# A change to a kernel

A Trainium2 kernel in raw Bass. Each change is traced through the code before it is run; then its result is given, and at the end why.

## The inputs

From the reference program:

~~~python
kernel_name = 'mk_gnn_resnorm_d4_gnn_r64_9af2a5'
~~~

The reference program's inputs, by name, type and shape:

~~~text
x: float32 [10000, 512]
src: int32 [2500]
dst: int32 [2500]
edge_attr_20: float32 [2500, 20]
edge_attr_4: float32 [2500, 4]
edge_attr_64: float32 [2500, 64]
edge_weight: float32 [2500]
L0_gnn_W1: float32 [1088, 512]
L0_gnn_b1: float32 [512]
L0_gnn_W2: float32 [512, 512]
L0_gnn_b2: float32 [512]
L0_gnn_W3: float32 [1024, 512]
L0_gnn_b3: float32 [512]
L0_gnn_W4: float32 [512, 512]
L0_gnn_b4: float32 [512]
L0_gnn_gamma: float32 [512]
L0_gnn_beta: float32 [512]
L1_gnn_W_l: float32 [512, 512]
L1_gnn_b_l: float32 [512]
L1_gnn_W_r: float32 [512, 512]
L1_gnn_gamma: float32 [512]
L1_gnn_beta: float32 [512]
L2_gnn_w_in2f_s: float32 [128, 32]
L2_gnn_w_in2f_v: float32 [128, 32]
L2_gnn_W1: float32 [20, 32]
L2_gnn_b1: float32 [32]
L2_gnn_W2: float32 [32, 192]
L2_gnn_b2: float32 [192]
L2_gnn_w_f2o1_s: float32 [64, 128]
L2_gnn_w_f2o1_v: float32 [64, 128]
L2_gnn_w_f2o2_s: float32 [128, 128]
L2_gnn_w_f2o2_v: float32 [128, 128]
L3_gnn_W: float32 [512, 1536]
~~~

## The kernel

This version passes the check below. Parts that the changes do not touch are left out, as marked.

~~~python
from contextlib import ExitStack, contextmanager
import numpy as np
import concourse.bass as bass
from concourse import mybir
F32 = mybir.dt.float32
I32 = mybir.dt.int32
ALU = mybir.AluOpType
ACT = mybir.ActivationFunctionType
AX_X = mybir.AxisListType.X
P = 128
N = 10000
D = 512
KB = D // P
E = 2500
EDGE_TILES = -(-E // P)
LAST_START = E - P
OVERLAP = (EDGE_TILES - 1) * P - LAST_START
ROWS = 10240
NODE_TILES = ROWS // P
USED_TILES = -(-N // P)
LAST_VALID_TILE = N // P
GROUP = 4
COUNT = 16
GROUPS = EDGE_TILES // GROUP
# ... lines 25 to 27 left out
HEADS = 8
HD = D // HEADS
ATT = D + HEADS
LN_EPS = 1e-5
# ... lines 32 to 38 stand in the diff
ACT_SET = "natural_log_exp_and_others"
MISH_ONE = 10.0
class Shared:
    pass
def at_rows(index_column):
    return bass.IndirectOffsetOnAxis(ap=index_column, axis=0)
def message_phase(nc, k):
    k.sum0 = nc.dram_tensor("sum0_counted", [ROWS, D + COUNT], F32).ap()
    with phase(nc, "m_") as (sb, ps, sem), ExitStack() as ctx:
# ... lines 48 to 51 left out
        bias = sb("bias", [P, 2, KB])
# ... lines 53 to 66 left out
        PARTS, FILLS = 4, 10
        COUNTS = (3, 3, 2, 2, 3, 3, 0, 0)
        row_i = sb("row_i", [P, E], I32)
        col_f = sb("col_f", [P, 2, EDGE_TILES])
        repeated, unique_f = sb("repeated", [P, 2, EDGE_TILES]), sb("unique_f", [P, 2, EDGE_TILES])
        counted = sb("counted", [P, E // PARTS])
# ... lines 73 to 86 left out
        const_done, v, src_rows_used, unique_done = sem("const"), sem("setup_v"), sem("src_rows_used"), sem("unique")
        pre_h, act_h, pos_done, h20_done, pre_w = sem("pre_h"), sem("act_h"), sem("pos"), sem("h20"), sem("pre_w")
        w_in, w2_in, w3_in, small_in = sem("w1_in"), sem("w2_in"), sem("w3_in"), sem("small_in")
# ... lines 90 to 103 left out
        CHUNKS = len(chunk)
        STEPS = CHUNKS // GROUPS
# ... lines 106 to 109 left out
        def _(sp):
            sp.dma_start(k.index[:, 0, :], k.src_cols).then_inc(cols_in, 16)
            sp.dma_start(k.index[:, 1, :], k.dst_cols).then_inc(cols_in, 16)
            sp.dma_start(w1[:, :, :], k.L0_W1[0:2 * D, :].rearrange("(c p) n -> p c n", p=P)).then_inc(w_in, 16)
            sp.dma_start(w1a[:, :], k.L0_W1[2 * D:2 * D + EDGE64, :]).then_inc(w_in, 16)
# ... lines 115 to 340 left out
        def _(dve):
# ... lines 342 to 377 left out
            def count(n):
                t, part = n // PARTS, n % PARTS
# ... lines 380 to 460 left out
        def sem(name):
            sems.append(nc.alloc_semaphore(prefix + name))
            return sems[-1]
# ... lines 464 to 467 left out
def row_scale(pool, k, var, mean, tmp, rstd, shift, done, base, norms=1):
    factor, add = (1.0, LN_EPS) if norms == 1 else (1.0 + LN_EPS + LN_EPS ** 2, LN_EPS ** 3)
# ... lines 470 to 477 left out
def dense_phase(nc, k):
    k.p = nc.dram_tensor("p_rows", [ROWS + 16, D], F32).ap()
    k.state = nc.dram_tensor("state", [ROWS, STATE], F32).ap()
    k.update = nc.dram_tensor("update", [ROWS, D], F32).ap()
    with phase(nc, "d_") as (sb, ps, sem), ExitStack() as ctx:
# ... lines 483 to 488 left out
        stats, mv, small = two("stats", (P, 2, 6)), two("mv", (P, 2, 2)), two("small", (P, 2, 4))
# ... lines 490 to 498 left out
        o_done, xb_done, y_done, st_done, mv_done, sc_done, yn_done, xbeta_done, yg_done, zz_done = (
# ... lines 500 to 504 left out
        wr_in, w4_in, rows_in, filled, tables_set = (
# ... lines 506 to 521 left out
        def rows(table, i):
# ... lines 523 to 607 left out
        def _(act):
# ... lines 609 to 620 left out
            def normalise_y(i, b):
# ... lines 622 to 624 left out
                nc.scalar.activation(yn[b][:, :], y[b][:, :], ACT.Identity, bias=small[b][:, 0, 2:3],
                                     scale=small[b][:, 0, 1:2]).then_inc(yn_done, 1)
            def u_turned_out(i, b):
# ... lines 628 to 630 left out
                nc.scalar.activation(uT[b][:, :, :], p_uT[:, :].rearrange("p (c n) -> p c n", c=KB), ACT.Copy,
                                     scale=-2.0).then_inc(uT_done, 1)
# ... lines 633 to 643 left out
            def normalise_x1(i, b):
# ... lines 645 to 648 left out
                nc.scalar.activation(x1[b][:, :], zz[b][:, :], ACT.Identity, bias=small[b][:, 1, 2:3],
                                     scale=small[b][:, 1, 1:2]).then_inc(x1_done, 1)
# ... lines 651 to 759 left out
def aggregate_phase(nc, k):
    with phase(nc, "a_") as (sb, ps, sem), ExitStack() as ctx:
        T, LINKS = EDGE_TILES, EDGE_TILES // 2
# ... lines 763 to 766 left out
        gamma, beta, bl, mean, var, tmp = (sb(n, [P, D])[:, :] for n in ("gamma", "beta", "bl", "mean", "var", "tmp"))
        rows_i = sb("rows_i", [P, E], I32)
        cross = sb("cross", [P, LINKS, P])
        SCRATCH = 5
        equal = k.dst_rows_sb[:, T - SCRATCH:T, :].rearrange("p t d -> p (t d)")
        col_f, one_f, out_f, seen, twin = (
            sb("col_f", [P, 2, T]), sb("one_f", [P, 2, T]), sb("out_f", [P, T]), sb("seen", [P, T]), sb("twin", [P, LINKS]))
# ... lines 774 to 781 left out
        w_in, rows_in, turned, turned_out, a_done, s_out, scattered = (
            sem(n) for n in ("w_in", "rows_in", "turned", "turned_out", "done", "s_out", "scattered"))
# ... lines 784 to 795 left out
        def _(pool):
# ... lines 797 to 806 left out
            for g in range(LINKS):
# ... lines 808 to 813 left out
                for t in (2 * g, 2 * g + 1):
                    pool.indirect_dma_start(k.p[:, :], at_rows(link[:, t:t + 1]), tile_sum[:, t, :], None,
                                            compute_op=ALU.add).then_inc(scattered, 16)
# ... lines 817 to 857 left out
        def _(act):
# ... lines 859 to 880 left out
            nc.scalar.activation(tmp, mean, ACT.Square).then_inc(mean_sq, 1)
# ... lines 882 to 884 left out
            nc.scalar.activation(var, var, ACT.Exp, scale=-0.5).then_inc(dev_done, 1)
        @block.vector
        def _(dve):
# ... lines 888 to 895 left out
            def ready(ins):
                setup[0] += 1
                ins.then_inc(cols, 1)
                dve.wait_ge(cols, setup[0])
# ... lines 900 to 904 left out
            for g in range(LINKS):
                mask = nc.vector.tensor_scalar(cross[:, g, :], rows_i[:, 2 * g * P:(2 * g + 1) * P],
                                               col_f[:, 1, 2 * g + 1:2 * g + 2], None, ALU.is_equal)
                if g < LINKS - 1:
                    mask.then_inc(cross_done, 1)
            ready(mask)
            dve.sem_inc(dst_used, 1)
            ready(nc.vector.tensor_reduce(twin[:, :], cross[:, :, :], AX_X, ALU.max))
# ... lines 913 to 915 left out
            wide = lambda col: col.rearrange("p (g a) -> p g a", a=1)
            ready(nc.vector.tensor_scalar(odd(out_f[:, :]), odd(away), float(N), None, ALU.is_ge))
            ready(nc.vector.tensor_tensor(wide(twin[:, :]), wide(twin[:, :]), odd(out_f[:, :]), ALU.max))
            ready(nc.vector.tensor_scalar(odd(out_f[:, :]), odd(col_f[:, 1, :]), other_row[:, 0:1], -1.0, ALU.subtract,
                                          ALU.mult))
            ready(nc.vector.tensor_tensor(odd(out_f[:, :]), odd(out_f[:, :]), wide(twin[:, :]), ALU.mult))
# ... lines 922 to 930 stand in the diff
            nc.vector.tensor_copy(k.unique[:, 1, :], out_f[:, :]).then_inc(firsts, 1)
            for t in range(T):
# ... lines 933 to 943 left out
            step(nc.vector.tensor_scalar(mean, p_sum[:, :], 1.0 / N, None, ALU.mult))
# ... lines 945 to 954 left out
def tail_buffers(nc, k):
    k.tail = ExitStack()
    sb = lambda name, shape: k.tail.enter_context(nc.sbuf_tensor("pair_" + name, shape, F32, side="right"))
    sem = lambda name: k.tail.enter_context(nc.semaphore("pair_" + name))
# ... lines 959 to 961 left out
        some(ROW_BUFS, n, [P, 2]) for n in ("total", "neg", "ss", "rstd", "shift"))
# ... lines 963 to 965 left out
    k.pair_p_in, k.pair_gone, k.pair_filled, k.pair_added = (
        [sem(f"{n}{i}") for i in range(ROW_BUFS)] for n in ("p_in", "gone", "filled", "added"))
    k.quotient, k.quotient_steps, k.quotient_done = sb("quotient", [P, D]), sem("quotient_steps"), sem("quotient")
    k.pair_x1_in = [sem(f"x1_in{i}") for i in range(2)]
    k.pair_scaled, k.pair_shifted, k.pair_leaky, k.pair_y, k.pair_ready, k.tile_squared, k.tile_sc, k.tile_out = (
        sem(n) for n in ("scaled", "shifted", "leaky", "y", "ready", "squared", "sc", "out"))
# ... lines 972 to 976 left out
def reciprocal_deviation(nc, k, act, var, neg_mean, rstd, shift, done, base, norms=1, over=1):
    n = var.shape[-1]
    col = 0 if norms == 1 else 1
    nc.scalar.activation(rstd, var, ACT.Ln, bias=k.eps[:, col:col + 1], scale=norm_factors(norms)[0] / over
                         ).then_inc(done, 1)
    act.wait_ge(done, base + 1)
    nc.scalar.activation(rstd, rstd, ACT.Exp, scale=-0.5).then_inc(done, 1)
    act.wait_ge(done, base + 2)
    for i in range(n):
# ... lines 986 to 998 stand in the diff
    assert done == 2 * PAIRS
    return tiles
def rows_of_pair(table, j):
    return table[j * 2 * P:(j + 1) * 2 * P, :].rearrange("(p a) d -> p a d", a=2)
def pair_load_p(nc, k, sp, j):
    if j >= ROW_BUFS:
        sp.wait_ge(k.pair_gone[j % ROW_BUFS], 16 * (j // ROW_BUFS))
    sp.dma_start(k.pair_rows[j % ROW_BUFS][:, :, :], rows_of_pair(k.p, j)).then_inc(k.pair_p_in[j % ROW_BUFS], 16)
def filled_times(j):
# ... lines 1008 to 1017 stand in the diff
    b = j % ROW_BUFS
    pool.wait_ge(k.pair_filled[b], 16 * filled_times(j))
    nc.gpsimd.dma_start(k.pair_rows[b][:, :, :], rows_of_pair(k.p, j), accum_op=ALU.add).then_inc(k.pair_added[b], 16)
# ... lines 1021 to 1024 left out
def pair_store(nc, k, sp, j):
    sp.wait_ge(k.tile_out, 2 * (j + 1))
    sp.dma_start(rows_of_pair(k.out, j), k.pair_rows[j % ROW_BUFS][:, :, :]).then_inc(k.pair_gone[j % ROW_BUFS], 16)
def pair_leaky(nc, k, dve, j):
    b = j % ROW_BUFS
    a = k.pair_rows[b][:, :, :]
    wide = lambda row: row[:, :].rearrange("p (a d) -> p a d", a=1).to_broadcast([P, 2, D])
# ... lines 1032 to 1035 left out
    nc.vector.tensor_tensor(a, a, wide(k.bn_scale), ALU.mult).then_inc(k.pair_scaled, 1)
    dve.wait_ge(k.pair_scaled, j + 1)
    if j < PLAIN:
        nc.vector.tensor_tensor(a, a, wide(k.bn_shift), ALU.add).then_inc(k.pair_shifted, 1)
# ... lines 1040 to 1042 left out
def pair_means(nc, k, dve, j):
# ... lines 1044 to 1046 left out
    for s in range(2):
        row = k.pair_rows[b][:, s, :]
        nc.vector.scalar_tensor_tensor(out=row, in0=k.pair_x1[j % 2][:, s, :], scalar=2.0, in1=row, op0=ALU.mult,
                                       op1=ALU.add, accum_out=k.pair_total[b][:, s:s + 1]).then_inc(k.pair_y, 1)
# ... lines 1051 to 1053 left out
def tile_normalise(nc, k, act, u):
    j, s = u // 2, u % 2
    b, one = j % ROW_BUFS, slice(s, s + 1)
    row, neg = k.pair_rows[b][:, s, :], k.pair_neg[b][:, one]
# ... lines 1058 to 1063 left out
    nc.scalar.activation(row, row, ACT.Identity, bias=k.pair_shift[b][:, one], scale=k.pair_rstd[b][:, one]
                         ).then_inc(k.tile_out, 1)
def edge_rows_phase(nc, k):
    tail_buffers(nc, k)
    with phase(nc, "e_") as (sb, ps, sem), ExitStack() as ctx:
        T = EDGE_TILES
        ws, wv = sb("ws", [P, F]), sb("wv", [P, F])
        other = [sb(f"other{i}", [P, D]) for i in range(4)]
        a, y = ([sb(f"{n}{i}", [P, 2, D]) for i in range(2)] for n in ("a", "y"))
        featT = [sb(f"featT{i}", [P, D]) for i in range(2)]
        total, neg, squares, rstd, shift = (
            [sb(f"{n}{i}", [P, 2]) for i in range(2)] for n in ("total", "neg", "squares", "rstd", "shift"))
        scratch = [sb(f"scratch{i}", [P, D]) for i in range(2)]
        edge, part, sumT = ([sb(f"{n}{i}", [P, w]) for i in range(2)]
                            for n, w in (("edge", 8 * F), ("part", 3 * F), ("sumT", 2 * P)))
        update = [sb(f"update{i}", [P, D]) for i in range(4)]
# ... lines 1080 to 1086 stand in the diff
        turned, turned_out, feat, s_part, v_part, dot, edge_done, s_done, s_out, u_done, u_out = (
            sem(n) for n in ("turned", "turned_out", "feat", "s_part", "v_part", "dot", "edge", "s_done", "s_out",
                             "u_done", "u_out"))
        scattered, cleared, o1v_in, o2_scaled, o1_turned, o1_out, o12_done, o12_out = (
            sem(n) for n in ("scat", "cleared", "o1v_in", "o2_scaled", "o1_turned", "o1_out", "o12", "o12_out"))
        def rows_of(u):
            return (k.dst_rows_sb, k.src_rows_sb)[u % 2][:, u // 2, :]
        def x1_of(u):
            return other[u % 4][:, :] if u % 2 == 0 else rows_of(u)
        block = ctx.enter_context(nc.Block())
        @block.sync
        def _(sp):
            sp.dma_start(ws[:, :], k.L2_ws).then_inc(w_in, 16)
            sp.dma_start(wv[:, :], k.L2_wv).then_inc(w_in, 16)
# ... lines 1101 to 1103 left out
            sp.dma_start(w_s[0:2 * F, :], k.L2_o1s).then_inc(w_in, 16)
            sp.dma_start(k.o2s[:, :], k.L2_o2s).then_inc(o1v_in, 16)
            for j in range(PLAIN):
# ... lines 1107 to 1122 stand in the diff
            def scatter(t):
                pool.wait_ge(u_out, t + 1)
                if t:
                    pool.wait_ge(scattered, 16 * t)
                pool.indirect_dma_start(k.update[:, :], at_rows(k.unique[:, 0, t:t + 1]), update[t % 4][:, :], None,
                                        compute_op=ALU.add).then_inc(scattered, 16)
# ... lines 1129 to 1144 left out
        def _(dve):
            wide = lambda row: row[:, :].rearrange("p (a d) -> p a d", a=1).to_broadcast([P, 2, D])
            def norm(t):
                b = t % 2
                if t >= 2:
# ... lines 1150 to 1161 stand in the diff
                dve.wait_ge(leaky, t + 1)
                if t >= 2:
                    dve.wait_ge(x2_done, 2 * t - 2)
                for s in range(2):
                    u = 2 * t + s
                    if s == 0:
                        dve.wait_ge(other_in[u % 4], 16 * (u // 4 + 1))
                    nc.vector.scalar_tensor_tensor(out=y[b][:, s, :], in0=x1_of(u), scalar=2.0, in1=a[b][:, s, :],
                                                   op0=ALU.mult, op1=ALU.add, accum_out=total[b][:, s:s + 1]
                                                   ).then_inc(y_done, 1)
                dve.wait_ge(y_done, 2 * t + 2)
                nc.vector.tensor_scalar(neg[b][:, :], total[b][:, :], -1.0 / D, None, ALU.mult).then_inc(ready, 1)
            def message(t):
# ... lines 1175 to 1182 left out
                nc.vector.tensor_tensor(e4[:, :, 0, :], s.to_broadcast([P, 4, F]), a4[:, 0:4, :], ALU.mult
                                        ).then_inc(s_part, 1)
                nc.vector.tensor_tensor(e4[:, 1:4, 1, :], v, a4[:, 7:8, :].to_broadcast([P, 3, F]), ALU.mult
# ... lines 1186 to 1188 left out
                nc.vector.tensor_tensor(part[b][:, :].rearrange("p (c f) -> p c f", c=3), v, a4[:, 4:7, :], ALU.mult
                                        ).then_inc(dot, 1)
                dve.wait_ge(dot, t + 1)
                nc.vector.tensor_reduce(e4[:, 0, 1, :], part[b][:, :].rearrange("p (c f) -> p f c", c=3), AX_X,
                                        ALU.add).then_inc(edge_done, 1)
# ... lines 1194 to 1213 stand in the diff
                b = t % 2
                act.wait_ge(ready, t + 1)
                if t:
                    act.wait_ge(squared, 2 * t)
                for s in range(2):
                    nc.scalar.activation(scratch[s][:, :], y[b][:, s, :], ACT.Square, bias=neg[b][:, s:s + 1],
                                         accum_out=squares[b][:, s:s + 1]).then_inc(squared, 1)
                act.wait_ge(squared, 2 * t + 2)
                reciprocal_deviation(nc, k, act, squares[b][:, :], neg[b], rstd[b][:, :], shift[b], sc, 4 * t, over=D)
                for s in range(2):
                    nc.scalar.activation(rows_of(2 * t + s), y[b][:, s, :], ACT.Identity, bias=shift[b][:, s:s + 1],
                                         scale=rstd[b][:, s:s + 1]).then_inc(x2_done, 1)
# ... lines 1226 to 1230 left out
            def sum_out(t):
# ... lines 1232 to 1234 left out
                nc.scalar.activation(sumT[t % 2][:, :], p_S[t % 2][:, 0:2 * P], ACT.Copy, scale=(2 * F) ** -0.5
                                     ).then_inc(s_out, 1)
            def update_out(t):
# ... lines 1238 to 1243 stand in the diff
            nc.scalar.activation(o1vT[:, :], p_U[0][:, 0:P], ACT.Copy).then_inc(o1_out, 1)
            act.wait_ge(o12_done, 1)
            nc.scalar.activation(w_low[0:2 * F, :], p_U[1][0:2 * F, 0:B], ACT.Copy).then_inc(o12_out, 1)
# ... lines 1247 to 1258 left out
        def _(pe):
# ... lines 1260 to 1303 left out
            pe.wait_ge(w_in, 48)
# ... lines 1305 to 1319 left out
def values_phase(nc, k):
    with phase(nc, "f_") as (sb, ps, sem), ExitStack() as ctx:
        T, ROWS_AHEAD, STEPS = EDGE_TILES, 4, EDGE_TILES + 4
# ... lines 1323 to 1325 left out
        total, neg, squares, rstd, shift = (
# ... lines 1327 to 1337 left out
        new, part = sb("new", [P, STATE]), sb("part", [P, HEADS, HD + 1])
        fall, factor = sb("fall", [P, 2, HEADS]), sb("factor", [P, 2, HEADS])
# ... lines 1340 to 1342 left out
        rows_in = [sem(f"rows_in{i}") for i in range(ROWS_AHEAD)]
        turned, turned_out, logs_done, pos_done, ssp_done, ssp_turned, ssp_out, second_done, second_out, y_done = (
            sem(n) for n in ("turned", "turned_out", "logs", "pos", "ssp", "ssp_turned", "ssp_out", "second",
                             "second_out", "y"))
        ready, squared, sc, x3_done = (sem(n) for n in ("ready", "squared", "sc", "x3"))
        q_done, q_out, k_done, prod_done, aw_done, aw_turned, aw_out, spread_done, away_done, cand_done = (
            sem(n) for n in ("q_done", "q_out", "k_done", "prod", "aw", "aw_turned", "aw_out", "spread", "away",
                             "cand"))
        top_done, less_done, heads_set = (sem(n) for n in ("top", "less", "heads_set"))
# ... lines 1352 to 1367 stand in the diff
            return (k.src_rows_sb, k.dst_rows_sb)[s][:, t, :]
        def state_parts(buf):
            return buf[:, 0:ATT].rearrange("p (h f) -> p h f", h=HEADS)
        block = ctx.enter_context(nc.Block())
        @block.sync
        def _(sp):
            sp.dma_start(k.wqk, k.L3_W[:, 0:2 * D].rearrange("(c p) n -> p c n", p=P)).then_inc(k.wqk_in, 16)
            sp.dma_start(k.wv[:, :, :], k.L3_W[:, 2 * D:3 * D].rearrange("(c p) n -> p c n", p=P)).then_inc(k.wqk_in, 16)
            for j in range(PAIRS):
                if j + 2 < PAIRS:
                    pair_load_x1(nc, k, sp, j + 2)
                if j:
                    pair_store(nc, k, sp, j - 1)
# ... lines 1381 to 1388 stand in the diff
                if t >= ROWS_AHEAD:
                    pool.wait_ge(x3_done, 2 * (t - ROWS_AHEAD) + 2)
                for s in range(2):
                    pool.indirect_dma_start(y[t % ROWS_AHEAD][:, s, :], None, k.update[:, :],
                                            at_rows(k.index[:, s, t:t + 1])).then_inc(rows_in[t % ROWS_AHEAD], 16)
            def gather_state(t):
                if t:
                    pool.wait_ge(gone, 16 * t)
                pool.indirect_dma_start(old[t % 2][:, 0:STATE], None, k.state[:, :],
                                        at_rows(k.index[:, 0, t:t + 1])).then_inc(old_in, 16)
            def scatter_state(t):
# ... lines 1400 to 1405 stand in the diff
            nc.gpsimd.memset(head_rows[0:HEADS, :, :], 0.0).then_inc(heads_set, 1)
            pool.wait_ge(heads_set, 1)
            nc.gpsimd.affine_select(head_rows[0:HEADS, :, :], head_rows[0:HEADS, :, :], pattern=[[1, HEADS], [0, P]],
                                    base=0, channel_multiplier=-1, compare_op=ALU.not_equal, fill=1.0
                                    ).then_inc(heads_set, 1)
            given = HERE[0]
            for step in range(STEPS):
# ... lines 1413 to 1415 left out
                    if t + 1 < T:
                        gather_state(t + 1)
                if step + 2 < T:
                    gather_rows(step + 2)
                if step + 1 < STEPS:
# ... lines 1421 to 1449 stand in the diff
                pe.wait_ge(x3_done, 2 * t + s + 1)
                if t:
# ... lines 1452 to 1473 left out
            def product(out, xT, w, done):
                for c in range(KB):
                    last = nc.tensor.matmul(out[:, :], xT[:, c, :], w[:, c, :], start=(c == 0), stop=(c == KB - 1))
                last.then_inc(done, 1)
# ... lines 1478 to 1488 left out
            def turn_scores(t):
                pe.wait_ge(aw_done, t + 1)
                nc.tensor.transpose(p_k[0:HEADS, 0:P], k.scores[:, t, :], k.ident[:, :]).then_inc(aw_turned, 1)
# ... lines 1492 to 1538 left out
        def _(act):
# ... lines 1540 to 1548 left out
            def logarithms(t):
                act.wait_ge(rows_in[t % ROWS_AHEAD], 32 * (t // ROWS_AHEAD + 1))
                if t:
                    act.wait_ge(ssp_done, t)
                nc.scalar.activation(logs[:, :, :], y[t % ROWS_AHEAD][:, :, 0:B], ACT.Abs).then_inc(logs_done, 1)
                act.wait_ge(logs_done, 3 * t + 1)
                nc.scalar.activation(logs[:, :, :], logs[:, :, :], ACT.Exp, scale=-1.0).then_inc(logs_done, 1)
                act.wait_ge(logs_done, 3 * t + 2)
                nc.scalar.activation(logs[:, :, :], logs[:, :, :], ACT.Ln, bias=1.0).then_inc(logs_done, 1)
# ... lines 1558 to 1567 left out
            def x3_squares(t, s):
                b, u = t % 2, 2 * t + s
                act.wait_ge(ready, t + 1)
# ... lines 1571 to 1574 left out
            def x3_rows(t):
# ... lines 1576 to 1578 left out
                for s in range(2):
                    nc.scalar.activation(rows_of(t, s), y[t % ROWS_AHEAD][:, s, :], ACT.Identity, bias=shift[b][:, s:s + 1],
                                         scale=rstd[b][:, s:s + 1]).then_inc(x3_done, 1)
            def query_out(t):
# ... lines 1583 to 1585 left out
                nc.scalar.activation(q[:, :], p_qv[:, :], ACT.Copy, scale=float(HD) ** -0.5).then_inc(q_out, 1)
            def scores_out(t):
# ... lines 1588 to 1590 left out
                nc.scalar.activation(scoresT[:, :], p_k[0:HEADS, 0:P], ACT.Copy).then_inc(aw_out, 1)
            def away_from(t):
# ... lines 1593 to 1595 left out
                nc.scalar.activation(away[:, :], same, ACT.Copy, bias=-BIG, scale=BIG).then_inc(away_done, 1)
            def weights(t):
# ... lines 1598 to 1600 left out
                nc.scalar.activation(both[:, :, HD], less[:, :], ACT.Exp).then_inc(weighed, 1)
            def state_factors(t):
                act.wait_ge(fall_done, t + 1)
# ... lines 1604 to 1609 stand in the diff
                a, b, c, d, e = step, step - 1, step - 2, step - 3, step - 4
                early, between = (TILES[step] + 2) // 3, (TILES[step] + 1) // 3
                late = HERE[step - 1] if step else 0
# ... lines 1613 to 1633 left out
                if 0 <= d < T:
                    weights(d)
                if 0 <= b < T:
# ... lines 1637 to 1652 stand in the diff
                dve.wait_ge(logs_done, 3 * t + 3)
                if t:
                    dve.wait_ge(ssp_done, t)
                nc.vector.tensor_scalar(pos[:, :, :], y[t % ROWS_AHEAD][:, :, 0:B], 0.0, None, ALU.max).then_inc(pos_done, 1)
# ... lines 1657 to 1659 left out
                nc.vector.scalar_tensor_tensor(out=ssp[t % 2][:, :, :], in0=logs[:, :, :], scalar=-LOG2, in1=pos[:, :, :],
                                               op0=ALU.add, op1=ALU.add).then_inc(ssp_done, 1)
            def residual(t):
                b, rows = t % 2, y[t % ROWS_AHEAD]
                dve.wait_ge(second_out, t + 1)
                for s in range(2):
                    nc.vector.scalar_tensor_tensor(out=rows[:, s, :], in0=rows[:, s, :], scalar=1.0, in1=rows_of(t, s),
                                                   op0=ALU.mult, op1=ALU.add, accum_out=total[b][:, s:s + 1]
                                                   ).then_inc(y_done, 1)
                dve.wait_ge(y_done, 2 * t + 2)
                if t >= 2:
                    dve.wait_ge(x3_done, 2 * t - 2)
                nc.vector.tensor_scalar(neg[b][:, :], total[b][:, :], -1.0 / D, None, ALU.mult).then_inc(ready, 1)
            def scores(t):
# ... lines 1674 to 1679 left out
                nc.vector.tensor_reduce(k.scores[:, t, :], prod[:, :].rearrange("p (h f) -> p h f", h=HEADS), AX_X,
                                        ALU.add).then_inc(aw_done, 1)
            def tile_maximum(t):
# ... lines 1683 to 1687 left out
                nc.vector.tensor_tensor(cand[:, :, :], p_S[:, :, :].rearrange("p a (h e) -> p (a h) e", h=HEADS // 2),
                                        away[:, :].rearrange("p (a e) -> p a e", a=1).to_broadcast([P, HEADS, P]),
                                        ALU.add).then_inc(cand_done, 1)
# ... lines 1691 to 1706 left out
            def new_maximum(t):
# ... lines 1708 to 1715 left out
                nc.vector.tensor_tensor(fall[:, :, :], buf[:, ATT:STATE + HEADS].rearrange("p (a h) -> p a h", a=2),
                                        top.rearrange("p (a h) -> p a h", a=1).to_broadcast([P, 2, HEADS]),
                                        ALU.subtract).then_inc(fall_done, 1)
            def merge(t):
                wide = lambda i: factor[:, i, :].rearrange("p (h a) -> p h a", a=1).to_broadcast([P, HEADS, HD + 1])
                dve.wait_ge(factors, t + 1)
                dve.wait_ge(s_done, t + 1)
                nc.vector.tensor_tensor(state_parts(new), state_parts(old[t % 2]), wide(0), ALU.mult
                                        ).then_inc(scaled, 1)
                if t:
                    dve.wait_ge(merged, t)
                nc.vector.tensor_tensor(
                    part[:, :, :].rearrange("p (a h) f -> p a h f", a=2),
                    p_S[:, :, 0:ATT // 2].rearrange("p a (h f) -> p a h f", h=HEADS // 2),
                    wide(1).rearrange("p (a h) f -> p a h f", a=2), ALU.mult).then_inc(part_done, 1)
# ... lines 1731 to 1736 stand in the diff
                if 0 <= d < T:
                    scores(d)
                if 0 <= e < T:
                    new_maximum(e)
                    merge(e)
                if HERE[step]:
# ... lines 1743 to 1747 left out
                if HERE[step]:
                    pair_means(nc, k, dve, pair)
                if 0 <= d < T:
# ... lines 1751 to 1790 stand in the diff
PASSED = ["L0_gnn_W1", "L0_gnn_b1", "L0_gnn_W2", "L0_gnn_b2", "L0_gnn_W3", "L0_gnn_b3", "L0_gnn_W4", "L0_gnn_b4",
          "L0_gnn_gamma", "L0_gnn_beta", "L1_gnn_W_l", "L1_gnn_b_l", "L1_gnn_W_r", "L1_gnn_gamma", "L1_gnn_beta",
# ... lines 1793 to 1795 left out
def build(nc, args, out, debug=None):
# ... lines 1797 to 1837 left out
    with ExitStack() as ctx:
        ctx.enter_context(nc.allow_non_contiguous_dma(reason="bias columns and strided weights"))
        sb = lambda name, shape, dt=F32: ctx.enter_context(nc.sbuf_tensor(name, shape, dt))
        sem = lambda name: ctx.enter_context(nc.semaphore(name))
        k.ident, k.ones, k.minus_half = sb("ident", [P, P]), sb("ones", [P, P]), sb("minus_half", [P, 4])
        k.index, k.unique = sb("index", [P, 2, EDGE_TILES], I32), sb("unique", [P, 2, EDGE_TILES], I32)
# ... lines 1844 to 1847 left out
        k.filters = sb("filters", [P, EDGE_TILES, 8, F])
# ... lines 1849 to 1855 left out
        k.bn_scale, k.bn_shift = sb("bn_scale", [P, D]), sb("bn_shift", [P, D])
        k.src_rows_sb, k.dst_rows_sb = sb("src_rows_sb", [P, EDGE_TILES, D]), sb("dst_rows_sb", [P, EDGE_TILES, D])
# ... lines 1858 to 1861 left out
            [sb(f"plain_{n}{i}", [P, w]) for i in range(2)] for n, w in (("stats", 6), ("mv", 2)))
# ... lines 1863 to 1865 left out
        k.plain_p_in, k.plain_x1_in, k.plain_gone = (
            [sem(f"plain_{n}{i}") for i in range(PLAIN_BUFS)] for n in ("p_in", "x1_in", "gone"))
        k.plain_scaled, k.plain_shifted, k.plain_leaky, k.plain_y, k.plain_st, k.plain_mv_done, k.plain_sc, k.plain_out = (
            sem("plain_" + n) for n in ("scaled", "shifted", "leaky", "y_done", "st", "mv_done", "sc", "out"))
# ... lines 1870 to 1906 left out
~~~

## The check

Each version is built for the chip and then run in the instruction-level simulator with its race detector on. The run must end, and the outputs must be finite and agree with the reference within bounds. A version can fail by a data race, a semaphore race, a deadlock, NaN or inf, wrong values, a read of memory that it has not written, or a refusal by the build. The simulator fills memory that was never written with NaN and refuses most reads of bytes that still belong to an earlier tile.

## Change 1, to the kernel above

~~~diff
--- before.py
+++ after.py
@@ -32,7 +32,7 @@
 PLAIN_BUFS = 0
 PAIRS = NODE_TILES // 2
 ROW_BUFS = 4
-PLAIN = 3
+PLAIN = 4
 STATE = ATT + HEADS
 LOG2 = 0.6931471805599453
 BIG = 3.0e38
@@ -922,9 +922,10 @@
             ready(nc.vector.tensor_tensor(odd(away), odd(out_f[:, :]), odd(col_f[:, 1, :]), ALU.add))
             nc.vector.tensor_copy(link[:, :], away).then_inc(linked, 1)
             dve.wait_ge(src_in, 16)
-            ready(nc.vector.memset(seen[:, 0:1], 0.0))
-            for t in range(1, T):
-                ready(nc.vector.tensor_scalar(equal[:, 0:t * P], rows_i[:, 0:t * P], col_f[:, 0, t:t + 1], None,
+            ready(nc.vector.memset(seen[:, T - 1:T], 0.0))
+            for t in range(T - 1):
+                later = min((t + 1) * P, LAST_START)
+                ready(nc.vector.tensor_scalar(equal[:, later:E], rows_i[:, later:E], col_f[:, 0, t:t + 1], None,
                                               ALU.is_equal, ALU.add, accum_out=seen[:, t:t + 1]))
             ready(nc.vector.tensor_scalar(seen[:, :], seen[:, :], float(ROWS), None, ALU.mult))
             ready(nc.vector.tensor_tensor(out_f[:, :], seen[:, :], one_f[:, 0, :], ALU.add))
@@ -986,13 +987,13 @@
         nc.scalar.activation(shift[:, i:i + 1], neg_mean[:, i:i + 1], ACT.Copy, scale=rstd[:, i:i + 1]).then_inc(done, 1)
     act.wait_ge(done, base + 2 + n)
 def plain_plan(steps):
-    plan = [3, 3, 2, 2] + [2 - i % 2 for i in range(steps - 6)] + [1, 2]
+    plan = [2] * (steps - 4) + [0] * 4
     assert sum(plan) == PAIRS
     return plan
 def tile_plan(plan):
     given, done, tiles = 0, 0, []
     for step in range(len(plan) + 1):
-        n = given - done if step < 5 or step == len(plan) else min(given - done, 3)
+        n = given - done if step < 5 or step == len(plan) else min(given - done, 4)
         tiles.append(n)
         done += n
         given += 2 * (plan[step] if step < len(plan) else 0)
@@ -1008,10 +1009,7 @@
     return len([i for i in range(PLAIN, j + 1) if i % ROW_BUFS == j % ROW_BUFS])
 def pair_fill(nc, k, sp, j):
     b = j % ROW_BUFS
-    if j >= ROW_BUFS:
-        sp.wait_ge(k.pair_gone[b], 16 * (j // ROW_BUFS))
-    else:
-        sp.wait_ge(k.quotient_done, 1)
+    sp.wait_ge(k.pair_gone[b], 16 * (j // ROW_BUFS))
     sp.dma_start(k.pair_rows[b][:, :, :], k.quotient[:, :].rearrange("p (a d) -> p a d", a=1).to_broadcast([P, 2, D])
                  ).then_inc(k.pair_filled[b], 16)
 def pair_add_p(nc, k, pool, j):
@@ -1080,7 +1078,7 @@
         o1v, o1vT, o2v = sb("o1v", [P, B]), sb("o1vT", [B, P]), sb("o2v", [B, B])
         w_s, w_low, w_high = (k.pair_scratch[:, i * B:(i + 1) * B] for i in range(3))
         p_T, p_F, p_S, p_U = ([ps(f"p_{n}{i}", [P, D]) for i in range(2)] for n in "TFSU")
-        w_in = sem("w_in")
+        w_in, filled, added = sem("w_in"), [sem(f"filled{i}") for i in range(2)], [sem(f"added{i}") for i in range(2)]
         other_in = [sem(f"other_in{i}") for i in range(4)]
         dst_scaled, src_scaled, shifted, leaky, y_done, ready, squared, sc, x2_done = (
             sem(n) for n in ("dst_scaled", "src_scaled", "shifted", "leaky", "y", "ready", "squared", "sc", "x2"))
@@ -1107,16 +1105,22 @@
                 pair_load_p(nc, k, sp, j)
             for j in range(2):
                 pair_load_x1(nc, k, sp, j)
-            pair_fill(nc, k, sp, PLAIN)
+            sp.wait_ge(k.quotient_done, 1)
+            for t in range(2, T):
+                sp.wait_ge(src_scaled, t - 1)
+                sp.dma_start(other[(2 * t + 1) % 4][:, :], k.quotient[:, :]).then_inc(filled[t % 2], 16)
             sp.wait_ge(scattered, 16 * T)
         @block.gpsimd
         def _(pool):
             def gather(u):
-                if u >= 4:
-                    if u % 2 == 0:
-                        pool.wait_ge(y_done, u - 3)
-                    else:
-                        pool.wait_ge(src_scaled, u // 2 - 1)
+                if u >= 4 and u % 2 == 0:
+                    pool.wait_ge(y_done, u - 3)
+                if u >= 4 and u % 2 == 1:
+                    t = u // 2
+                    pool.wait_ge(filled[t % 2], 16 * (t // 2))
+                    pool.indirect_dma_start(other[u % 4][:, :], None, k.p[:, :], at_rows(k.index[:, 0, t:t + 1]),
+                                            compute_op=ALU.add).then_inc(added[t % 2], 16)
+                    return
                 table, side = (k.x1, 1) if u % 2 == 0 else (k.p, 0)
                 pool.indirect_dma_start(other[u % 4][:, :], None, table[:, :],
                                         at_rows(k.index[:, side, u // 2:u // 2 + 1])).then_inc(other_in[u % 4], 16)
@@ -1150,12 +1154,17 @@
                     dve.wait_ge(y_done, 2 * t - 2)
                 nc.vector.tensor_tensor(a[b][:, 0, :], rows_of(2 * t), k.bn_scale[:, :], ALU.mult).then_inc(dst_scaled, 1)
                 u = 2 * t + 1
-                dve.wait_ge(other_in[u % 4], 16 * (u // 4 + 1))
+                if t < 2:
+                    dve.wait_ge(other_in[u % 4], 16)
+                else:
+                    dve.wait_ge(added[t % 2], 16 * (t // 2))
                 nc.vector.tensor_tensor(a[b][:, 1, :], other[u % 4][:, :], k.bn_scale[:, :], ALU.mult
                                         ).then_inc(src_scaled, 1)
                 dve.wait_ge(dst_scaled, t + 1)
                 dve.wait_ge(src_scaled, t + 1)
-                nc.vector.tensor_tensor(a[b][:, :, :], a[b][:, :, :], wide(k.bn_shift), ALU.add).then_inc(shifted, 1)
+                ends = a[b][:, :, :] if t < 2 else a[b][:, 0:1, :]
+                shift_row = wide(k.bn_shift) if t < 2 else k.bn_shift[:, :].rearrange("p (a d) -> p a d", a=1)
+                nc.vector.tensor_tensor(ends, ends, shift_row, ALU.add).then_inc(shifted, 1)
                 dve.wait_ge(shifted, t + 1)
                 nc.vector.scalar_tensor_tensor(out=a[b][:, :, :], in0=a[b][:, :, :], scalar=0.01, in1=a[b][:, :, :],
                                                op0=ALU.mult, op1=ALU.max).then_inc(leaky, 1)
@@ -1194,20 +1203,23 @@
             dve.wait_ge(o1v_in, 64)
             nc.vector.tensor_scalar(o2v[:, :], o2v[:, :], float(B) ** -0.5, None, ALU.mult).then_inc(o2_scaled, 1)
             nc.vector.tensor_scalar(k.o2s[:, :], k.o2s[:, :], float(B) ** -0.5, None, ALU.mult).then_inc(k.o2s_scaled, 1)
+            def quotient():
+                scale, small, n = k.bn_scale[:, :], update[3][:, :], 0
+                for f in (lambda: nc.vector.tensor_tensor(small, scale, scale, ALU.mult),
+                          lambda: nc.vector.tensor_scalar(small, small, 1e-36, 1e-18, ALU.is_lt, ALU.mult),
+                          lambda: nc.vector.tensor_tensor(scale, scale, small, ALU.add),
+                          lambda: nc.vector.reciprocal(small, scale)):
+                    f().then_inc(k.quotient_steps, 1)
+                    n += 1
+                    dve.wait_ge(k.quotient_steps, n)
+                nc.vector.tensor_tensor(k.quotient[:, :], k.bn_shift[:, :], small, ALU.mult).then_inc(k.quotient_done, 1)
             for t in range(T + 2):
                 if t < T:
                     norm(t)
+                if t == 0:
+                    quotient()
                 if t >= 2:
                     message(t - 2)
-            scale, small, n = k.bn_scale[:, :], a[0][:, 0, :], 0
-            for f in (lambda: nc.vector.tensor_tensor(small, scale, scale, ALU.mult),
-                      lambda: nc.vector.tensor_scalar(small, small, 1e-36, 1e-18, ALU.is_lt, ALU.mult),
-                      lambda: nc.vector.tensor_tensor(scale, scale, small, ALU.add),
-                      lambda: nc.vector.reciprocal(small, scale)):
-                f().then_inc(k.quotient_steps, 1)
-                n += 1
-                dve.wait_ge(k.quotient_steps, n)
-            nc.vector.tensor_tensor(k.quotient[:, :], k.bn_shift[:, :], small, ALU.mult).then_inc(k.quotient_done, 1)
         @block.scalar
         def _(act):
             def x2_rows(t):
@@ -1238,6 +1250,8 @@
                 act.wait_ge(u_done, t + 1)
                 if t >= 4:
                     act.wait_ge(scattered, 16 * (t - 3))
+                if t == 3:
+                    act.wait_ge(k.quotient_done, 1)
                 nc.scalar.activation(update[t % 4][:, :], p_U[t % 2][:, :], ACT.Copy).then_inc(u_out, 1)
             nc.scalar.preload_act_table_set(ACT_SET)
             act.wait_ge(o1_turned, 1)
@@ -1352,16 +1366,12 @@
         weighed, v_done, vw_done, s_done, old_in, new_top, fall_done, factors, scaled, part_done, merged, gone = (
             sem(n) for n in ("weighed", "v_done", "vw", "s_done", "old_in", "new_top", "fall", "factors", "scaled",
                              "part", "merged", "gone"))
-        G, SUM_BUFS = T // 2, 3
-        sums = [k.filters[:, :, :, :].rearrange("p t c f -> p (t c f)")[:, i * 2 * STATE:(i + 1) * 2 * STATE].rearrange(
-            "p (s w) -> p s w", s=2) for i in range(SUM_BUFS)]
-        inv = [sb(f"inv{i}", [P, 2, HEADS]) for i in range(2)]
-        o_stats, o_mv = ([sb(f"o_{n}{i}", [P, 2, w]) for i in range(2)] for n, w in (("stats", 6), ("mv", 2)))
-        o_neg, o_rstd, o_shift = ([sb(f"o_{n}{i}", [P, 2]) for i in range(2)] for n in ("neg", "rstd", "shift"))
-        sums_in = [sem(f"sums_in{i}") for i in range(SUM_BUFS)]
-        out_gone = [sem(f"out_gone{i}") for i in range(ROWS_AHEAD)]
-        inv_done, att, o_y_done, st, mv_done, o_ready, o_sc, out_done = (
-            sem(n) for n in ("inv", "att", "o_y", "st", "mv", "o_ready", "o_sc", "out"))
+        inv = sb("inv", [P, HEADS])
+        o_stats, o_mv = ([sb(f"o_{n}{i}", [P, w]) for i in range(2)] for n, w in (("stats", 6), ("mv", 2)))
+        o_neg, o_rstd, o_shift = ([sb(f"o_{n}{i}", [P, 1]) for i in range(2)] for n in ("neg", "rstd", "shift"))
+        inv_done, att, o_y_done, st, mv_done, o_ready, o_sc, out_done, out_gone = (
+            sem(n) for n in ("inv", "att", "o_y", "st", "mv", "o_ready", "o_sc", "out", "out_gone"))
+        WRITTEN = (0, 8, T - 3, T)
         HERE = plain_plan(STEPS)
         TILES = tile_plan(HERE)
         def rows_of(t, s):
@@ -1381,8 +1391,7 @@
                 if ROW_BUFS <= j + 3 < PAIRS:
                     pair_fill(nc, k, sp, j + 3)
             pair_store(nc, k, sp, PAIRS - 1)
-            for b in range(ROWS_AHEAD):
-                sp.wait_ge(out_gone[b], 32 * len(range(b, G, ROWS_AHEAD)))
+            sp.wait_ge(out_gone, 16 * T)
         @block.gpsimd
         def _(pool):
             def gather_rows(t):
@@ -1400,6 +1409,10 @@
                 pool.wait_ge(merged, t + 1)
                 pool.indirect_dma_start(k.state[:, :], at_rows(k.unique[:, 0, t:t + 1]), new[:, :], None
                                         ).then_inc(gone, 16)
+            def scatter_out(t):
+                pool.wait_ge(out_done, t + 1)
+                pool.indirect_dma_start(k.out[:, :], at_rows(k.unique[:, 1, t:t + 1]), k.src_rows_sb[:, t, :], None,
+                                        bounds_check=N - 1, oob_is_err=False).then_inc(out_gone, 16)
             gather_rows(0)
             gather_rows(1)
             gather_state(0)
@@ -1421,29 +1434,12 @@
                     for j in range(given, given + HERE[step + 1]):
                         pair_add_p(nc, k, pool, j)
                     given += HERE[step + 1]
-            pool.wait_ge(gone, 16 * T)
-            def gather_sums(g):
-                if g >= SUM_BUFS:
-                    pool.wait_ge(att, 2 * (g - SUM_BUFS + 1))
-                for s in range(2):
-                    pool.indirect_dma_start(sums[g % SUM_BUFS][:, s, :], None, k.state[:, :],
-                                            at_rows(k.index[:, 0, 2 * g + s:2 * g + s + 1])
-                                            ).then_inc(sums_in[g % SUM_BUFS], 16)
-            def scatter_rows(g):
-                for s in range(2):
-                    t = 2 * g + s
-                    pool.wait_ge(out_done, t + 1)
-                    pool.indirect_dma_start(k.out[:, :], at_rows(k.unique[:, 1, t:t + 1]), y[g % ROWS_AHEAD][:, s, :],
-                                            None, bounds_check=N - 1, oob_is_err=False
-                                            ).then_inc(out_gone[g % ROWS_AHEAD], 16)
-            for g in range(SUM_BUFS):
-                gather_sums(g)
-            for b in range(ROW_BUFS):
-                pool.wait_ge(k.pair_gone[b], 16 * (PAIRS // ROW_BUFS))
-            for g in range(G):
-                if g + SUM_BUFS < G:
-                    gather_sums(g + SUM_BUFS)
-                scatter_rows(g)
+                if step == STEPS - 3:
+                    for b in range(ROW_BUFS):
+                        pool.wait_ge(k.pair_gone[b], 16 * (PAIRS // ROW_BUFS))
+                if step >= STEPS - 3:
+                    for i in range(WRITTEN[step - STEPS + 3], WRITTEN[step - STEPS + 4]):
+                        scatter_out(i)
         @block.tensor
         def _(pe):
             def turn_x3(t, s):
@@ -1604,6 +1600,12 @@
                 if t:
                     act.wait_ge(part_done, t)
                 nc.scalar.activation(factor[:, :, :], fall[:, :, :], ACT.Exp).then_inc(factors, 1)
+            def source_rows(t):
+                b, row = t % 2, k.src_rows_sb[:, t, :]
+                act.wait_ge(o_ready, t + 1)
+                reciprocal_deviation(nc, k, act, o_mv[b][:, 1:2], o_neg[b], o_rstd[b][:, :], o_shift[b], o_sc, 3 * t)
+                nc.scalar.activation(row, row, ACT.Identity, bias=o_shift[b][:, 0:1], scale=o_rstd[b][:, 0:1]
+                                     ).then_inc(out_done, 1)
             nc.scalar.preload_act_table_set(ACT_SET)
             unit = 0
             for step in range(STEPS + 1):
@@ -1637,16 +1639,11 @@
                     x3_squares(b, 0)
                     x3_squares(b, 1)
                     x3_rows(b)
+                if 0 <= e < T:
+                    source_rows(e)
                 for u in range(unit + early + between, unit + TILES[step]):
                     tile_normalise(nc, k, act, u)
                 unit += TILES[step]
-            for g in range(G):
-                b, rows = g % 2, y[g % ROWS_AHEAD]
-                act.wait_ge(o_ready, g + 1)
-                reciprocal_deviation(nc, k, act, o_mv[b][:, :, 1], o_neg[b], o_rstd[b][:, :], o_shift[b], o_sc, 4 * g)
-                for s in range(2):
-                    nc.scalar.activation(rows[:, s, :], rows[:, s, :], ACT.Identity, bias=o_shift[b][:, s:s + 1],
-                                         scale=o_rstd[b][:, s:s + 1]).then_inc(out_done, 1)
         @block.vector
         def _(dve):
             def softplus(t):
@@ -1731,6 +1728,29 @@
                 dve.wait_ge(scaled, t + 1)
                 dve.wait_ge(part_done, t + 1)
                 nc.vector.tensor_tensor(state_parts(new), state_parts(new), part[:, :, :], ALU.add).then_inc(merged, 1)
+            def attend(t):
+                b, row, mean = t % 2, k.src_rows_sb[:, t, :], part[:, :, 0:HD]
+                dve.wait_ge(merged, t + 1)
+                if t:
+                    dve.wait_ge(att, t)
+                nc.vector.reciprocal(inv[:, :], state_parts(new)[:, :, HD]).then_inc(inv_done, 1)
+                dve.wait_ge(inv_done, t + 1)
+                if t:
+                    dve.wait_ge(o_y_done, t)
+                nc.vector.tensor_tensor(mean, state_parts(new)[:, :, 0:HD],
+                                        inv[:, :].rearrange("p (h a) -> p h a", a=1).to_broadcast([P, HEADS, HD]),
+                                        ALU.mult).then_inc(att, 1)
+                dve.wait_ge(att, t + 1)
+                nc.vector.tensor_tensor(row.rearrange("p (h f) -> p h f", h=HEADS), mean,
+                                        row.rearrange("p (h f) -> p h f", h=HEADS), ALU.add).then_inc(o_y_done, 1)
+                dve.wait_ge(o_y_done, t + 1)
+                if t >= 2:
+                    dve.wait_ge(out_done, t - 1)
+                nc.vector.bn_stats(o_stats[b][:, :], row).then_inc(st, 1)
+                dve.wait_ge(st, t + 1)
+                nc.vector.bn_aggr(o_mv[b][:, :], o_stats[b][:, :]).then_inc(mv_done, 1)
+                dve.wait_ge(mv_done, t + 1)
+                nc.vector.tensor_scalar(o_neg[b][:, :], o_mv[b][:, 0:1], -1.0, None, ALU.mult).then_inc(o_ready, 1)
             pair = 0
             for step in range(STEPS):
                 a, b, c, d, e = step, step - 1, step - 2, step - 3, step - 4
@@ -1751,40 +1771,12 @@
                     weigh_values(d)
                 if a < T:
                     softplus(a)
+                if 0 <= e < T:
+                    attend(e)
                 for j in range(pair + 1, pair + HERE[step]):
                     pair_leaky(nc, k, dve, j)
                     pair_means(nc, k, dve, j)
                 pair += HERE[step]
-            dve.wait_ge(x3_done, 2 * T)
-            for g in range(G):
-                b, c, rows = g % 2, g % SUM_BUFS, y[g % ROWS_AHEAD]
-                heads = [sums[c][:, s, 0:ATT].rearrange("p (h f) -> p h f", h=HEADS) for s in range(2)]
-                dve.wait_ge(sums_in[c], 32 * (g // SUM_BUFS + 1))
-                if g >= 2:
-                    dve.wait_ge(att, 2 * g - 2)
-                for s in range(2):
-                    nc.vector.reciprocal(inv[b][:, s, :], heads[s][:, :, HD]).then_inc(inv_done, 1)
-                dve.wait_ge(inv_done, 2 * g + 2)
-                if g >= ROWS_AHEAD:
-                    dve.wait_ge(out_gone[g % ROWS_AHEAD], 32 * (g // ROWS_AHEAD))
-                for s in range(2):
-                    nc.vector.tensor_tensor(
-                        rows[:, s, :].rearrange("p (h f) -> p h f", h=HEADS), heads[s][:, :, 0:HD],
-                        inv[b][:, s, :].rearrange("p (h a) -> p h a", a=1).to_broadcast([P, HEADS, HD]), ALU.mult
-                        ).then_inc(att, 1)
-                dve.wait_ge(att, 2 * g + 2)
-                nc.vector.tensor_tensor(rows[:, :, :], rows[:, :, :], k.src_rows_sb[:, 2 * g:2 * g + 2, :], ALU.add
-                                        ).then_inc(o_y_done, 1)
-                dve.wait_ge(o_y_done, g + 1)
-                if g >= 2:
-                    dve.wait_ge(out_done, 2 * g - 2)
-                for s in range(2):
-                    nc.vector.bn_stats(o_stats[b][:, s, :], rows[:, s, :]).then_inc(st, 1)
-                for s in range(2):
-                    dve.wait_ge(st, 2 * g + s + 1)
-                    nc.vector.bn_aggr(o_mv[b][:, s, :], o_stats[b][:, s, :]).then_inc(mv_done, 1)
-                dve.wait_ge(mv_done, 2 * g + 2)
-                nc.vector.tensor_scalar(o_neg[b][:, :], o_mv[b][:, :, 0], -1.0, None, ALU.mult).then_inc(o_ready, 1)
 def attended_rows_phase(nc, k):
     k.tail.close()
 TABLES = [("sum0", D), ("x1", D), ("p", D), ("sum2", 8 * F), ("sum3", ATT), ("max3", HEADS)]
~~~

### Trace

1. Hunks in order.
- `PLAIN` 3 to 4.
- `seen` loop: memset of column T-1, compare against later edges, writes `equal[:, later:E]`.
- `plain_plan` becomes 2 per step, then four 0; `tile_plan` cap 3 to 4.
- `pair_fill` loses the `quotient_done` branch.
- New semaphores `filled[2]`, `added[2]`.
- Edge SP: `pair_fill(PLAIN)` removed; fills of `other[(2t+1)%4]` from `k.quotient`.
- Edge Pool: odd u >= 4 becomes an accumulating gather from `k.p`.
- `norm`: waits on `added`; shift only on half 0 for t >= 2.
- `quotient()` moves behind `norm(0)`, scratch `update[3]`, rewrites `k.bn_scale`.
- `update_out(3)` waits on `quotient_done`.
- Values phase: `sums` removed; `inv`, `o_*` shrink; one `out_gone`; `WRITTEN`.
- SP final wait on `out_gone`; `scatter_out`; Pool tail folded into the last three steps.
- ScalarE `source_rows`, VectorE `attend` added; both tail loops removed.

2. Counts. T = 20, STEPS = 24, PAIRS = 40. The plan is 20 × 2 = 40, so the assert holds. In `tile_plan`, steps 0 to 4 give 0, 4, 4, 4, 4; steps 5 to 20 give 4 each; the total is 80. `WRITTEN` gives steps 21, 22, 23 the tiles 0-7, 8-16, 17-19: 20 scatters, matching `16 * T` = 320.

3. Extent of `equal`. It holds SCRATCH × D = 2560 columns and E = 2500, so `equal[:, later:E]` fits. LAST_START = 2372. For t = 0 later = 128; for t = 17 it is 2304; for t = 18 it is min(2432, 2372) = 2372, width 128. Tile 19 loses nothing, since `seen[:, 19]` = 0. Each instruction is closed by `ready`. `k.unique[:, 1]` now names the last tile of a source, where `new` holds the full running state, which fits `attend`.

4. Pair fills. SP runs `pair_fill(j + 3)` for `ROW_BUFS <= j + 3`, so the first fill is pair 4, waiting on `pair_gone[0] >= 16` after `pair_store(0)` in the same trip. Pairs 0-3 are loaded by `range(PLAIN)`. `filled_times(4)` = 1 and `filled_times(8)` = 2, both matching the fills of buffer 0. `k.quotient` is written a phase earlier; the body of `phase` is left out.

5. Chain on `other[1]` and `other[3]`. For t = 2: SP waits `src_scaled >= 1` (the read of `other[1]` in `norm(0)`), fills it, `filled[0]` reaches 16; Pool waits 16 × 1, adds, `added[0]` reaches 16; VectorE waits 16 × 1. For t = 19: `src_scaled >= 18` is `norm(17)` on `other[3]`, and `filled[1]` and `added[1]` are awaited at 16 × 9 = 144, the ninth odd t from 3. A fill for t + 2 needs `norm(t)`, so each semaphore has one DMA in flight. The values are (q + p) × scale = shift + p × scale. The order in which Pool calls `gather` is left out; `quotient` itself needs only `norm(0)`, so the printed lines form no cycle.

6. `update[3]` as scratch. It is first written by `scale * scale` in `quotient`, each step followed by a wait on `quotient_steps`. ScalarE overwrites it in `update_out(3)` behind `act.wait_ge(k.quotient_done, 1)`, which follows the last read of `small`.

7. Is the write `tensor_tensor(scale, scale, small, ALU.add)` to `k.bn_scale` ordered against its readers? Both reads in `norm(0)` are closed by `dve.wait_ge(dst_scaled, 1)` and `dve.wait_ge(src_scaled, 1)`. `norm(1)` follows `wait_ge(k.quotient_steps, 3)` and 4. The last instruction only reads `bn_shift` and `small`, and `norm(1)` writes neither. Ordered on both sides.

8. `attend(t)` reads `new`. Who writes `new` next? In the columns that `attend` reads, `merge(t+1)`: `tensor_tensor(state_parts(new), state_parts(old[t % 2]), wide(0), ...)`. The reads are followed on VectorE by `wait_ge(inv_done, t + 1)` and `wait_ge(att, t + 1)`, so they are complete before any later VectorE instruction. The write before them is closed by `wait_ge(merged, t + 1)`.

9. `attend` writes `part[:, :, 0:HD]` as `mean`. The earlier reader is the add that increments `merged`, awaited at entry. The later writer is `merge(t+1)`; the read of `mean` is closed by `wait_ge(o_y_done, t + 1)`. No printed line on another engine reads `part`.

10. `attend(t)` overwrites `k.src_rows_sb[:, t, :]` in place, which is `rows_of(t, 0)`. ScalarE wrote it in `x3_rows(t)`, and TensorE reads it in `turn_x3` behind `x3_done`. The removed block carried `dve.wait_ge(x3_done, 2 * T)`. Does another chain cover it? `merge(t)` waits `s_done >= t + 1`, a TensorE product that fills `p_S` from weights built on scores of tile t, and these come from q and k of the turned rows. The Trainium skill, "TensorE: Matmul & The Clock Gate", states that matmuls start and complete in program order, and a transpose is a matmul. So `s_done` completes after the transposes of tile t, and VectorE has also seen `x3_done` through TensorE's wait. The bodies of those TensorE functions are left out. The read in `residual(t)` is closed by `wait_ge(y_done, 2 * t + 2)`.

11. Statistics buffers. `bn_stats` into `o_stats[b]` at t waits `out_done >= t - 1`, meaning `source_rows(t-2)` is done, which covers ScalarE's reads of `o_mv[b]`, `o_neg[b]`, and on ScalarE side `o_rstd[b]`, `o_shift[b]` through `o_ready`. With n = 1, `reciprocal_deviation` increments `o_sc` three times, matching base 3t. The row is 512 wide into 6 statistics, fp32 in SBUF.

12. Waits between engines within a step. At step s ScalarE waits `o_ready` for e = s - 4 after `x3_rows(s-1)`. VectorE reaches `attend(e)` after `merge(e)` (needs `state_factors(e)`), `pair_means`, `weigh_values(d)` (needs `weights(d)`, printed earlier in the ScalarE step) and `softplus(a)` (needs `logarithms(a)`). The positions of `logarithms` and `state_factors` are left out, but the printed text between `x3_rows(b)` and the end of the step holds only `source_rows` and tiles, so both come before it. The late tiles of step s belong to pairs given up to step s - 1; VectorE's first pair of step s reuses an x1 buffer released by VectorE itself and a row buffer four pairs back, normalised in step s - 1. No cycle there.

13. Pool tail. At step 21 Pool waits `pair_gone[b] >= 160`. The last pairs are given in step 19 and normalised in step 20, and their adds were issued in step 18, so the wait does not depend on later Pool work. `scatter_out(16)` at step 22 needs `source_rows(16)` of step 20. `scatter_out(19)` needs `merge(19)`, whose `gather_state(19)` is issued earlier in Pool's loop, before step 23's scatters. The plain stores to `k.out` precede every scatter. Several scatters are in flight on `out_gone`; the only wait is the full 320, which the Trainium skill, "DMA: Bandwidth & Descriptors", treats as all landed. Rows kept are distinct across tiles by step 3. The removed `pool.wait_ge(gone, 16 * T)` leaves the last state scatter unawaited in the printed lines, and no printed line reads `k.state` afterwards.

14. Weighing. No printed line shows a certain fault. The riskiest new access is the in-place write of `k.src_rows_sb[:, t, :]` in `attend`, closed by `dve.wait_ge(s_done, t + 1)` in `merge` followed by `wait_ge(merged, t + 1)`. Residual risks lie in the omitted Pool order of the edge phase and the omitted first lines of `merge`'s neighbours. The forecast is a pass.

Verdict before the run: it passes the check (chance of passing: 62 in 100).

### Result

The version failed with a data race.

~~~text
RaceCondition: Single-core race (core 0)
READ(pair_rows2) without proper synchronization with prior op WRITE(pair_rows2) that updates pair_added2 to 16, but this READ only waited on pair_added2 >= 0 since its last clear or decrement (100 increments before that are not counted). The prior op is SDMA packets on SWDGE queue 0 (qPoolDynamic) engines 0,1,2,3,4,5,6,7,8,9,10,11,12,13,14,15 (#187 on engine 0).
Prior Instruction I-7566 :  PL DMACopy wait:S[pair_filled2]>=0 out=[dt.float32@pair_rows2_set:[[1024, 128], [1, 1024]]] in=[dt.float32@p_rows_set+262144:[[1024, 128], [1, 1024]]] queue=qPoolDynamic mode=Copy oob_is_err=True cce_op=AluOpType.add single_packet=False ant_dge_precooked=False  update:S[pair_added2]+=16
Current Instruction I-11057 : DVE TensorTensor wait:S[pair_p_in2]>=16 out=[dt.float32@pair_rows2_set:[[1024, 128], [1, 1024]]] in=[dt.float32@pair_rows2_set:[[1024, 128], [1, 1024]], dt.float32@bn_scale_set:[[512, 128], [0, 2], [1, 512]]] op=AluOpType.mult  update:S[pair_scaled]++1
~~~

## Trying a fix

The message names two accesses to `pair_rows2`. The prior one, I-7566, is Pool's accumulating DMA from `p_rows` at offset 262144, which is row 512 and therefore pair 2; its wait is `pair_filled2 >= 0`. The current one, I-11057, is VectorE's multiply in `pair_leaky`, which waits for the plain load, `pair_p_in2 >= 16`, and never for `pair_added2`. Pool starts at `given = HERE[0]`. That was 3, equal to `PLAIN`; `plan = [2] * (steps - 4) + [0] * 4` makes it 2 while `PLAIN` is 4. Step 0 therefore adds p to pairs 2 and 3, already loaded whole, and `filled_times` gives them 0. Pool must start its adds at `PLAIN` yet advance `given` by plan, so its range is the place. Separately, the change dropped the wait that drained the last `gone` increment; SP's closing waits can supply it.

~~~diff
--- before.py
+++ after.py
@@ -1392,4 +1392,5 @@
                     pair_fill(nc, k, sp, j + 3)
             pair_store(nc, k, sp, PAIRS - 1)
+            sp.wait_ge(gone, 16 * T)
             sp.wait_ge(out_gone, 16 * T)
         @block.gpsimd
@@ -1432,5 +1433,5 @@
                     gather_rows(step + 2)
                 if step + 1 < STEPS:
-                    for j in range(given, given + HERE[step + 1]):
+                    for j in range(max(given, PLAIN), given + HERE[step + 1]):
                         pair_add_p(nc, k, pool, j)
                     given += HERE[step + 1]
~~~

At Pool step 0 the range becomes `range(4, 4)`, so pairs 2 and 3 get no add; step 1 adds pairs 4 and 5 behind their first fills. Pairs 4 to 39 are each filled and added once. The 20 state scatters reach 320, so the SP wait can end. The remaining risk is a second fault hidden so far: the in-place rows of `attend`, the last-occurrence masks with the overlapping last tile, or left-out waits. A pass is somewhat more likely than not. Chance of passing: 73 in 100.

The patched version passed the check.

The run confirms that the two hunks together pass (the patched version was not run on a chip). The `max(given, PLAIN)` hunk cures the fault: the extra adds on pairs 2 and 3 are gone, and both plain loads and the plan of 2 per step stay. The `gone` hunk restores, on SP, a wait that the change removed from Pool; no run tested it alone, so its need is not proven, and it may be more order than required.

## Why change 1 failed

The deciding rule comes from the code: pairs below `PLAIN` are loaded and never added to. Before the change `HERE[0]` and `PLAIN` were both 3, and that equality alone kept the Pool loop on filled pairs. Pair 3 likely had the same fault as the pair reported.

A chip would be harmed too (not run): p is added to rows that already receive it, and the Trainium skill, "DMA: Bandwidth & Descriptors", warns that nothing holds an accumulating DMA's destination between its read and its write.

The trace in hindsight. Step 4 checked the fills and the loads ("Pairs 0-3 are loaded by `range(PLAIN)`") and evaluated `filled_times` only at 4 and 8. It assumed that `pair_add_p` is called only for filled pairs. No step ran the Pool loop from its first trip; step 13 looked only at its end ("their adds were issued in step 18").

Step 2 already had the new plan of 2 per step. Set beside the printed `given = HERE[0]`, it was enough to place the first adds below `PLAIN`.

Step 14's "No printed line shows a certain fault" is therefore false, and the access it named as riskiest stands unchanged in the patched version. The counts in steps 2 and 4 hold on recount.

To carry over. When a change alters a threshold such as `PLAIN` and a schedule such as `plain_plan` together, run every unchanged loop that starts from the schedule's first entry for its first trip, and check on which side of the threshold its indices fall. A wait whose count evaluates to 0 there orders nothing.
